# Next-group Q and gate weight rounding moved from ScalarE to casting DMAs on the GpSimd queue, with a new split schedule

A Trainium2 kernel in raw Bass, reviewed for correctness before it was run.

## The reference

~~~python
import numpy as np
import jax
import jax.numpy as jnp
def _softmax(x, axis=-1):
    return jax.nn.softmax(x, axis=axis)
def _gelu(x):
    return jax.nn.gelu(x, approximate=True)
def _silu(x):
    return jax.nn.silu(x)
def _sigmoid(x):
    return jax.nn.sigmoid(x)
def _layernorm(x, axis=-1, eps=1e-05):
    m = jnp.mean(x, axis=axis, keepdims=True)
    v = jnp.var(x, axis=axis, keepdims=True)
    return (x - m) / jnp.sqrt(v + eps)
def _scatter_add(tgt, idx, src, axis=0):
    return tgt.at[idx].add(src)
def _segment_sum(src, seg, n):
    return jax.ops.segment_sum(src, seg, n)
kernel_name = 'mk_adaln_d1_jaxref_r8_8339ff'
def setup_inputs(seed: int=0):
    np.random.seed(seed)
    _w = jnp.asarray
    def _L0_attn_setup():
        import jax, jax.numpy as jnp
        import numpy as np
        from jax import lax
        H, KVH, D, CHUNK = (32, 8, 128, 128)
        ROPE_THETA = 10000.0
        RMS_EPS = 1e-05
        def _rope_tables(L):
            inv_freq = 1.0 / ROPE_THETA ** (jnp.arange(0, D, 2, dtype=jnp.float32) / D)
            ang = jnp.arange(L, dtype=jnp.float32)[:, None] * inv_freq
            cos = jnp.concatenate([jnp.cos(ang), jnp.cos(ang)], axis=-1)[:, None, :]
            sin = jnp.concatenate([jnp.sin(ang), jnp.sin(ang)], axis=-1)[:, None, :]
            return (cos, sin)
        def _apply_rope(x, cos, sin):
            half = D // 2
            rot = jnp.concatenate([-x[..., half:], x[..., :half]], axis=-1)
            return x * cos + rot * sin
        key = jax.random.key(seed)
        ks = jax.random.split(key, 10)
        B, L, HID = (1, 512, 512)
        s = lambda fan: 1.0 / np.sqrt(fan)
        return {'hidden_states': jax.random.normal(ks[0], (B, L, HID), jnp.float32), 'Wq': jax.random.normal(ks[1], (H * D, HID), jnp.float32) * s(HID), 'Wk': jax.random.normal(ks[2], (KVH * D, HID), jnp.float32) * s(HID), 'Wv': jax.random.normal(ks[3], (KVH * D, HID), jnp.float32) * s(HID), 'Wo': jax.random.normal(ks[4], (HID, H * D), jnp.float32) * s(H * D), 'Wg': jax.random.normal(ks[5], (H * D, HID), jnp.float32) * (s(HID) * 2 ** (-2.5)), 'Win': jax.random.normal(ks[6], (H, HID), jnp.float32) * s(HID), 'dt_bias': jnp.zeros((H,), jnp.float32), 'A_log_bias': jnp.log(jax.random.uniform(ks[7], (H,), jnp.float32, 1.0, 16.0)), 'gnorm_w': jnp.ones((D,), jnp.float32)}
    _L0_attn_in = _L0_attn_setup()
    def _L0_ffn_setup():
        import jax, jax.numpy as jnp
        import numpy as np
        HIDDEN = 512
        INTER = 1376
        key = jax.random.key(seed)
        k0, k1, k2, k3 = jax.random.split(key, 4)
        scale_h = 1.0 / np.sqrt(HIDDEN)
        scale_i = 1.0 / np.sqrt(INTER)
        return {'x': jax.random.normal(k0, (4, 32, HIDDEN), dtype=jnp.float32), 'w_gate': jax.random.normal(k1, (INTER, HIDDEN), dtype=jnp.float32) * scale_h, 'w_up': jax.random.normal(k2, (INTER, HIDDEN), dtype=jnp.float32) * scale_h, 'w_down': jax.random.normal(k3, (HIDDEN, INTER), dtype=jnp.float32) * scale_i}
    _L0_ffn_in = _L0_ffn_setup()
    _L0_c = _w((lambda *s: np.random.randn(*s).astype(np.float32) * 0.05)(4, 512))
    _L0_wmod = _w((lambda *s: np.random.randn(*s).astype(np.float32) * 0.05)(512, 6 * 512) * 512 ** (-0.5))
    _d = {'L0_attn_hidden_states': _L0_attn_in['hidden_states'], 'L0_attn_Wq': _L0_attn_in['Wq'], 'L0_attn_Wk': _L0_attn_in['Wk'], 'L0_attn_Wv': _L0_attn_in['Wv'], 'L0_attn_Wo': _L0_attn_in['Wo'], 'L0_attn_Wg': _L0_attn_in['Wg'], 'L0_attn_Win': _L0_attn_in['Win'], 'L0_attn_dt_bias': _L0_attn_in['dt_bias'], 'L0_attn_A_log_bias': _L0_attn_in['A_log_bias'], 'L0_attn_gnorm_w': _L0_attn_in['gnorm_w'], 'L0_ffn_w_gate': _L0_ffn_in['w_gate'], 'L0_ffn_w_up': _L0_ffn_in['w_up'], 'L0_ffn_w_down': _L0_ffn_in['w_down'], 'L0_c': _L0_c, 'L0_wmod': _L0_wmod}
    _x0 = _d['L0_attn_hidden_states']
    _d['L0_attn_hidden_states'] = jax.random.normal(jax.random.fold_in(jax.random.key(seed), 1), (4, 256, 512), dtype=_x0.dtype)
    del _x0
    return _d
def reference(L0_attn_hidden_states, L0_attn_Wq, L0_attn_Wk, L0_attn_Wv, L0_attn_Wo, L0_attn_Wg, L0_attn_Win, L0_attn_dt_bias, L0_attn_A_log_bias, L0_attn_gnorm_w, L0_ffn_w_gate, L0_ffn_w_up, L0_ffn_w_down, L0_c, L0_wmod):
    def _L0_attn_ref(hidden_states, Wq, Wk, Wv, Wo, Wg, Win, dt_bias, A_log_bias, gnorm_w):
        import jax, jax.numpy as jnp
        import numpy as np
        from jax import lax
        H, KVH, D, CHUNK = (32, 8, 128, 128)
        ROPE_THETA = 10000.0
        RMS_EPS = 1e-05
        def _rope_tables(L):
            inv_freq = 1.0 / ROPE_THETA ** (jnp.arange(0, D, 2, dtype=jnp.float32) / D)
            ang = jnp.arange(L, dtype=jnp.float32)[:, None] * inv_freq
            cos = jnp.concatenate([jnp.cos(ang), jnp.cos(ang)], axis=-1)[:, None, :]
            sin = jnp.concatenate([jnp.sin(ang), jnp.sin(ang)], axis=-1)[:, None, :]
            return (cos, sin)
        def _apply_rope(x, cos, sin):
            half = D // 2
            rot = jnp.concatenate([-x[..., half:], x[..., :half]], axis=-1)
            return x * cos + rot * sin
        B, L, HID = hidden_states.shape
        NC = L // CHUNK
        q = (hidden_states @ Wq.T).reshape(B, L, H, D)
        k = (hidden_states @ Wk.T).reshape(B, L, KVH, D)
        v = (hidden_states @ Wv.T).reshape(B, L, KVH, D)
        cos, sin = _rope_tables(L)
        q = _apply_rope(q, cos, sin)
        k = _apply_rope(k, cos, sin)
        k = jnp.repeat(k, H // KVH, axis=2)
        v = jnp.repeat(v, H // KVH, axis=2)
        dt = jax.nn.softplus(hidden_states @ Win.T + dt_bias)
        A = -jnp.exp(A_log_bias)
        g = dt * A
        def chunked(t):
            return t.transpose(0, 2, 1, 3).reshape(B, H, NC, CHUNK, D)
        qc, kc = (chunked(q), chunked(k))
        xc = chunked(v * dt[..., None])
        gc = g.transpose(0, 2, 1).reshape(B, H, NC, CHUNK)
        G = jnp.cumsum(gc, axis=-1)
        scores = jnp.einsum('bhnid,bhnjd->bhnij', qc, kc)
        idx = jnp.arange(CHUNK)
        causal = idx[:, None] >= idx[None, :]
        decay = jnp.where(causal, jnp.exp(G[..., :, None] - G[..., None, :]), 0.0)
        y_intra = jnp.einsum('bhnij,bhnjd->bhnid', scores * decay, xc)
        Glast = G[..., -1:]
        k_dec = kc * jnp.exp(Glast - G)[..., None]
        cstates = jnp.einsum('bhnjd,bhnje->bhnde', k_dec, xc)
        chunk_decay = jnp.exp(G[..., -1])
        def step(state, inp):
            dec, cs = inp
            return (state * dec + cs, state)
        init = jnp.zeros((B, H, D, D), hidden_states.dtype)
        _, prev = lax.scan(step, init, (chunk_decay.transpose(2, 0, 1)[..., None, None], cstates.transpose(2, 0, 1, 3, 4)))
        prev = prev.transpose(1, 2, 0, 3, 4)
        y_inter = jnp.einsum('bhnid,bhnde->bhnie', qc * jnp.exp(G)[..., None], prev)
        y = (y_intra + y_inter).reshape(B, H, L, D).transpose(0, 2, 1, 3)
        rms = jnp.sqrt(jnp.mean(jnp.square(y), axis=-1, keepdims=True) + RMS_EPS)
        y = y / rms * gnorm_w
        gate = (hidden_states @ Wg.T).reshape(B, L, H, D)
        y = y * (gate * jax.nn.sigmoid(gate))
        return y.reshape(B, L, H * D) @ Wo.T
    def _L0_ffn_ref(x, w_gate, w_up, w_down):
        import jax, jax.numpy as jnp
        import numpy as np
        HIDDEN = 512
        INTER = 1376
        gate = jax.nn.silu(jnp.einsum('bsh,ih->bsi', x, w_gate))
        up = jnp.einsum('bsh,ih->bsi', x, w_up)
        return jnp.einsum('bsi,hi->bsh', gate * up, w_down)
    x = L0_attn_hidden_states
    mod = (_silu(L0_c) @ L0_wmod).reshape(L0_c.shape[0], 6, 1, -1)
    sa, ca, ga, sb, cb, gb = (mod[:, 0], mod[:, 1], mod[:, 2], mod[:, 3], mod[:, 4], mod[:, 5])
    ga = (2 * (ga >= 0) - 1) * jnp.maximum(jnp.abs(ga), 0.25)
    gb = (2 * (gb >= 0) - 1) * jnp.maximum(jnp.abs(gb), 0.25)
    h = _layernorm(x, axis=-1) * (1 + ca) + sa
    x = x + ga * _L0_attn_ref(h, L0_attn_Wq, L0_attn_Wk, L0_attn_Wv, L0_attn_Wo, L0_attn_Wg, L0_attn_Win, L0_attn_dt_bias, L0_attn_A_log_bias, L0_attn_gnorm_w)
    h = _layernorm(x, axis=-1) * (1 + cb) + sb
    x = x + gb * _L0_ffn_ref(h, L0_ffn_w_gate, L0_ffn_w_up, L0_ffn_w_down)
    return x
_drawn_inputs = setup_inputs
def setup_inputs(seed=0):
    import zlib
    import numpy as np
    out = dict(_drawn_inputs(seed))
    spreads = {'L0_attn_dt_bias': (0.0, 0.1), 'L0_attn_gnorm_w': (1.0, 0.2)}
    factors = {}
    for name, (base, spread) in spreads.items():
        noise = np.random.default_rng([zlib.crc32(name.encode()), seed]).standard_normal(out[name].shape)
        drawn = base * np.exp(spread * noise) if base else spread * noise
        out[name] = jnp.asarray(drawn.astype(out[name].dtype))
    for name, factor in factors.items():
        out[name] = (out[name] * factor).astype(out[name].dtype)
    return out
~~~

## The kernel before

This version passed the check below.

Parts that the change does not touch are left out, as marked.

~~~python
import math
from contextlib import ExitStack
import concourse.bass as bass
from concourse import mybir
ALU = mybir.AluOpType
ACT = mybir.ActivationFunctionType
F32 = mybir.dt.float32
F32R = mybir.dt.float32r
P = 128
B, L, HID = 4, 256, 512
H, KVH, D = 32, 8, 128
CHUNK = 128
INTER = 1376
EPS = 1e-5
GRP = H // KVH
KT = HID // P
NT = B * L // P
CPB = L // CHUNK
IT = -(-INTER // P)
HALF = B * L // 2
assert CHUNK == P and D == P and CPB == 2 and HALF == 512 and GRP == 4 and NT == 8
C_ID, C_COST, C_SINT, C_COS, C_SIN, C_TRI, C_SEL, C_END = 0, 128, 384, 640, 896, 1152, 1280, 1288
LANE = 32
EXP_CAP = 1e18
MASKED = -1e30
DT_FLOOR = 1e-20
POOL_TILES = 5
FIRST_W = 2
W_ORDER = list(range(IT)) + list(range(FIRST_W))
FFN = [(i, it, half) for i, it in enumerate(W_ORDER)
       for half in ((0,) if i < FIRST_W else (1,) if i >= IT else (0, 1))]
LAST_OF = {i: max(e for e, f in enumerate(FFN) if f[0] == i) for i in range(len(W_ORDER))}
EARLY_E = 3
POOL_W = 3
TILE = 4 * HID
LN_SETS = ((0, 2), (2, 2), (4, 2), (6, 1), (7, 1))
POOL_SETS = 2
D_FIRST = 3
SERIES, INNER = (13, 11, 9, 7, 5, 3), 3
CHAIN_ABS = 3
CHAIN_SQUARE = CHAIN_ABS + 4
CHAIN_G = CHAIN_SQUARE + 1 + len(SERIES) + 4
CHAIN_DIFF = CHAIN_G + 1
CHAIN_END = CHAIN_DIFF + 2
GUARD_END = 4
SA, CA, GA, SB, CB, GB = range(6)
MODS = (SA, CA, GA, GB, SB, CB)
def split_hi(engine, hi, full):
    return engine.tensor_copy(hi, full)
def split_lo(engine, lo, full, hi):
    return engine.tensor_tensor(lo, full, hi.bitcast(F32), ALU.subtract)
def three_products(pe, out, w_hi, w_lo, x_hi, x_lo, first, last):
    pe.matmul(out, w_hi, x_hi, start=first, stop=False)
    pe.matmul(out, w_hi, x_lo, start=False, stop=False)
    return pe.matmul(out, w_lo, x_hi, start=False, stop=last)
def build(nc, x_in, cT_in, wmod_in, wq_in, wg_in, wkv_in, wo_in, win_in, rows_in, gnorm_in,
          wgu_in, wd_in, cst_in, out):
    modrow = nc.dram_tensor("modrow", (2, B * HID), F32, kind="Internal").ap()
    gT_dram = nc.dram_tensor("gT_dram", (H, B * L), F32, kind="Internal").ap()
    with ExitStack() as outer:
        place = {}
        def sb(name, shape, dt=F32, side=None):
            tensor = outer.enter_context(nc.sbuf_tensor(name, shape, dt, side=side))
            place[name] = nc.sbuf_top if side else nc.sbuf_base - 4 * math.prod(shape[1:])
            return tensor
        cst = sb("cst", [P, C_TRI])
# ... lines 67 to 76 left out
        layer(nc, outer, place, cst, x1, hT_hi, hT_lo, tok, modT, gnorm, ident, modrow, gT_dram,
              x_in, cT_in, wmod_in, wq_in, wg_in, wkv_in, wo_in, win_in, rows_in,
              gnorm_in, cst_in, wgu_in, wd_in, out, norm_rows, raw_pair)
class Norm:
    def __init__(self, ctx, nc, rows, x1, hT_hi, hT_lo, shift, scale, ident, banks, hf):
        def sem(name):
            return ctx.enter_context(nc.semaphore(name))
# ... lines 84 to 95 left out
        self.hi_done = sem("hi_done")
        self.lo_done = [sem(f"lo_done_{n}") for n in ("dve", "pool")]
    def vector_stats(self, dve, t):
        nc = self.nc
# ... lines 100 to 141 left out
    def vector_split_lo(self, dve, b):
        hi, lo = self.hT_hi[:, :, b * L:(b + 1) * L], self.hT_lo[:, :, b * L:(b + 1) * L]
        dve.wait_ge(self.hi_done, b + 1)
        split_lo(self.nc.vector, lo, self.hf[:, b % 2], hi).then_inc(self.lo_done[0], 1)
    def pool_split_lo(self, pool, b):
        hi, lo = self.hT_hi[:, :, b * L:(b + 1) * L], self.hT_lo[:, :, b * L:(b + 1) * L]
        pool.wait_ge(self.hi_done, b + 1)
        split_lo(self.nc.gpsimd, lo, self.hf[:, b % 2], hi).then_inc(self.lo_done[1], 1)
def layer(nc, ctx, place, cst, x1, hT_hi, hT_lo, tok, modT, gnorm, ident, modrow, gT_dram,
          x_in, cT_in, wmod_in, wq_in, wg_in, wkv_in, wo_in, win_in, rows_in,
          gnorm_in, cst_in, wgu_in, wd_in, out, norm_rows, raw_pair):
    with ExitStack() as inner:
        def sb(name, shape, dt=F32, side=None):
            tensor = ctx.enter_context(nc.sbuf_tensor(name, shape, dt, side=side))
            place[name] = nc.sbuf_top if side else nc.sbuf_base - 4 * math.prod(shape[1:])
            return tensor
        def over(name, shape, dt, address):
            return nc.alloc_sbuf_tensor_at(name, shape, dt, offset=address)
        def sem(name):
            return ctx.enter_context(nc.semaphore(name))
        wq_hi, wq_lo = (sb(n, [P, GRP, KT, D], F32R) for n in ("wq_hi", "wq_lo"))
        wg_hi, wg_lo = (sb(n, [P, GRP, KT, D], F32R) for n in ("wg_hi", "wg_lo"))
        wo_hi, wo_lo = (sb(n, [P, GRP, HID], F32R, "right") for n in ("wo_hi", "wo_lo"))
        wkv_hi, wkv_lo = (sb(n, [P, KT, 2 * D], F32R, "right") for n in ("wkv_hi", "wkv_lo"))
# ... lines 166 to 190 left out
        pairs = [ctx.enter_context(nc.psum_tensor(n, [P, 2, HALF], F32)) for n in ("ps_q_gt", "ps_kv_x", "ps_s_y", "ps_ss_o")]
# ... lines 192 to 221 left out
        sq_whole = over("sq_whole", [P, HALF], F32, place["sq_sum"])
        w_hi, w_lo = (over(n, [P, 2, KT, 2 * P], F32R, place[at])
                      for n, at in (("wgu_hi", "wq_hi"), ("wgu_lo", "wq_lo")))
        raw_w = [raw_pair, over("raw_gu", [P, KT, 2 * P], F32, place["sg"] + 2 * TILE)]
        hf2 = over("hf2", [P, 2, KT, L], F32, place["wg_hi"])
        xn2 = over("xn2", [P, 4, HID], F32, place["wg_lo"])
        prod = [raw[:].rearrange("p k d -> p (k d)") for raw in (raw_q, raw_g)]
# ... lines 229 to 232 left out
        homes = [c for n in ("sig", "q_cos", "q_sin", "wkv_lo", "wkv_hi") for c in cells_of[n]] \
            + qT_at[0:2] + [c for n in ("wo_lo", "wo_hi") for c in cells_of[n]] + qT_at[4:8] + sg_at[4:8] \
            + cells_of["dec"] + qT_at[2:4] + sg_at[0:2]
        assert place["dec"] + 20 * TILE <= place["sig"] and place["q_sin"] == place["sig"] + 2 * TILE
        a_hi, a_lo = {}, {}
        for e, (i, it, half) in enumerate(FFN):
# ... lines 239 to 243 left out
        raw_d += [raw_w[i % 2][:, j:j + 2].rearrange("p k n -> p (k n)")
                  for i in (len(W_ORDER) - 2, len(W_ORDER) - 1) for j in (0, 2)]
        D_AT_ONCE = len(raw_d) - 4
        d_hi = [over(f"d_hi{i}", [P, HID], F32R, place["wg_hi"] + i * TILE) for i in range(D_FIRST)]
        d_lo = [over(f"d_lo{i}", [P, HID], F32R, place["wg_lo"] + i * TILE) for i in range(D_FIRST)]
        for i in range(IT - D_FIRST):
            d_hi.append(hT_hi[:].rearrange("p k n -> p (k n)")[:, i * HID:(i + 1) * HID])
            d_lo.append(hT_lo[:].rearrange("p k n -> p (k n)")[:, i * HID:(i + 1) * HID])
        d_hi, d_lo = ([d if i >= D_FIRST else d[:] for i, d in enumerate(half)] for half in (d_hi, d_lo))
        res = [over(f"res{i}", [P, HID], F32, place[n] + D_FIRST * TILE)
               for i, n in enumerate(("wg_hi", "wg_lo"))]
        stats, mv, var, rstd = norm_rows
        cosT = cst[:, C_COST:C_COST + L].unsqueeze(1).broadcast_to([P, 2, L])
        sinT = cst[:, C_SINT:C_SINT + L].unsqueeze(1).broadcast_to([P, 2, L])
        cos_k = cst[:, C_COS:C_COS + L].rearrange("p (c d) -> p c d", c=CPB)
        sin_k = cst[:, C_SIN:C_SIN + L].rearrange("p (c d) -> p c d", c=CPB)
        wh_loaded = sem("wh_loaded")
        kv_loaded = sem("kv_loaded")
        wo_loaded = sem("wo_loaded")
        dec_loaded = sem("dec_loaded")
        wh_hi_done = sem("wh_hi_done")
        wh_split = sem("wh_split")
        kv_hi_done = sem("kv_hi_done")
        kv_split = sem("kv_split")
        wo_hi_done = sem("wo_hi_done")
        wo_late_hi = sem("wo_late_hi")
        wo_late = sem("wo_late")
        wo_split = sem("wo_split")
        q_ready = sem("q_ready")
        g_ready = sem("g_ready")
        kv_ready = sem("kv_ready")
        kt_ready = sem("kt_ready")
        s_ready = sem("s_ready")
        y_ready = sem("y_ready")
        x_ready = sem("x_ready")
        ss_ready = sem("ss_ready")
        o_ready = sem("o_ready")
        swap_done = sem("swap_done")
        qsin_done = sem("qsin_done")
        qcos_done = sem("qcos_done")
        rope_done = sem("rope_done")
        esig_done = sem("esig_done")
        cap_done = sem("cap_done")
# ... lines 287 to 348 left out
        xa_loaded = [sem(f"xa_loaded{i}") for i in range(3)]
        scaled = [sem(f"scaled_{n}") for n in ("pool", "dve")]
        residual = [sem(f"residual_{n}") for n in ("pool", "dve")]
        stats2_done = sem("stats2_done")
        mv2_done = sem("mv2_done")
# ... lines 354 to 359 left out
        hi2_done = sem("hi2_done")
        lo2_done = [sem(f"lo2_done_{n}") for n in ("pool", "dve")]
        w_loaded = [sem(f"wgu_loaded{i}") for i in range(2)]
        whi_done = sem("whi_done")
        wlo_done = [sem(f"wlo_done_{n}") for n in ("pool", "dve")]
        gate_ready = sem("gate_ready")
        up_ready = sem("up_ready")
# ... lines 367 to 385 left out
        def group_slice(g, b, size):
            g = g + 1 if b == B - 1 else g
            return bass.ds(g * size, size)
        def groups(engine, step, between):
            with engine.Fori(0, KVH - 1) as g:
                for t in range(NT):
                    step(g, t, True, True, True)
            for t in range(4):
                step(KVH - 1, t, True, True, False)
                between(t)
        def scale_sum(engine, who, t):
            engine.tensor_tensor(x1[:, t], x1[:, t], grow[:, t // CPB], ALU.mult)\
                .then_inc(scaled[who], 1)
        def add_x(engine, queue, who, t, n):
            queue.wait_ge(scaled[1 if t >= 3 else 0], t - 2 if t >= 3 else t + 1)
            queue.wait_ge(xa_loaded[0 if t < 2 else 1 if t < 6 else 2], 16 * (2 if t < 2 else 1))
            engine.tensor_tensor(x1[:, t], x1[:, t], x_again[t], ALU.add).then_inc(residual[who], 1)
        def down_bank(t):
            return (ps_s, ps_y)[t % 2]
        @block.sync
        def _(sp):
            def load_mod(m):
                sp.dma_start(wmod[m], wmod_in[m]).then_inc(mod_loaded[m], 16)
            def load_head(g, j, first=False):
                if not first:
                    sp.wait_ge(wh_split, g * 4 + j)
                sp.dma_start(raw_q[:], wq_in[bass.ds(g * 4 + j, 1)].rearrange("o p k d -> (o p) k d"))\
                    .then_inc(wh_loaded, 16)
                sp.dma_start(raw_g[:], wg_in[bass.ds(g * 4 + j, 1)].rearrange("o p k d -> (o p) k d"))\
                    .then_inc(wh_loaded, 16)
            def load_kv(g):
                sp.dma_start(raw_kv[:], wkv_in[bass.ds(g, 1)].rearrange("o p k d -> (o p) k d"))\
# ... lines 418 to 464 left out
            sp.wait_ge(rows_stored, 32)
            def step(g, t, project, next_batch, next_group):
                if t % 2 == 0 and next_batch:
                    sp.wait_ge(prob_done, g * 8 + (t + 1))
# ... lines 469 to 524 left out
        def _(pe):
            def q_block(g, t, first=False):
                half, j = (t // 4 + 1) % 2, t % 4
                gw = g + 1 if t >= 4 else g
# ... lines 529 to 535 left out
                last.then_inc(q_ready, 1)
            def g_block(g, t, k_from, k_to, first=False):
                half, j = (t // 4 + 1) % 2, t % 4
                if k_from == 0 and not first:
# ... lines 540 to 544 left out
                if k_to == KT:
                    last.then_inc(g_ready, 1)
            def kv_chunk(g, b, c):
                bn = (b + 1) % B
# ... lines 549 to 579 left out
            def mod_rows(m):
                pe.wait_ge(mod_loaded[m], 16)
                for k in range(KT):
                    nc.tensor.matmul(ps_rows[m][k * LANE:(k + 1) * LANE], silu_c[:, k], wmod[m][:, k],
                                     start=True, stop=True).then_inc(rows_ready, 1)
            def mod_turn(slot):
                pe.wait_ge(rows_copied, slot + 1)
# ... lines 587 to 672 left out
            def scores(g, t):
# ... lines 674 to 676 left out
                nc.tensor.matmul(ps_s.rearrange("p (h i) -> p h i", h=GRP),
                                 kT[:, b % 2, c * P:(c + 1) * P], qT[:, half, :, rows_of(t)],
                                 start=True, stop=True).then_inc(s_ready, 1)
            def y_product(g, t):
                b, c = t // 2, t % 2
# ... lines 682 to 693 left out
            def cross_scores(g, t):
                b, half = t // 2, t // 4
                nc.tensor.matmul(ps_x.rearrange("p (h i) -> p h i", h=GRP),
                                 kT[:, b % 2, 0:P], qT[:, half, :, rows_of(t + 1)],
                                 start=True, stop=True).then_inc(x_ready, 1)
            def square_sum(g, t):
                pe.wait_ge(sqhi_done, g * 8 + (t + 1))
                pe.wait_ge(sqlo_done, g * 8 + (t + 1))
                nc.tensor.matmul(ps_ss, ones[:], sq_parts[:], start=True, stop=True)\
                    .then_inc(ss_ready, 1)
            def step(g, t, project, next_batch, next_group):
                b, c = t // 2, t % 2
                scores(g, t)
# ... lines 707 to 748 left out
            def ln_turn(s):
                first, count = LN_SETS[s]
                pe.wait_ge(xn2_done, first + count)
                if s == 1:
                    pe.wait_ge(hf2_done, 1)
# ... lines 754 to 847 left out
        def _(act):
            def swap(g, t, first=False):
                act.wait_ge(q_ready, g * 8 + (t + 5))
                if not first:
# ... lines 852 to 854 left out
            def exp_gate(g, t):
                act.wait_ge(g_ready, g * 8 + (t + 5))
                nc.scalar.activation(sig[:], ps_g, ACT.Exp, scale=-1.0).then_inc(esig_done, 1)
            def sigmoid(g, t):
# ... lines 859 to 890 left out
            def copy_rows(n):
# ... lines 892 to 894 left out
                nc.scalar.activation(mod_part[n % 2], ps_rows[MODS[n]], ACT.Copy).then_inc(rows_copied, 1)
            def split_head_hi(g, j):
                act.wait_ge(wh_loaded, g * 128 + 32 * (j + 1))
                nc.scalar.activation(wq_hi[:, j], raw_q[:], ACT.Copy)
                nc.scalar.activation(wg_hi[:, j], raw_g[:], ACT.Copy).then_inc(wh_hi_done, 1)
            def split_kv_hi(g):
                act.wait_ge(kv_loaded, g * 16 + 16)
# ... lines 902 to 927 left out
            norm.scalar_modulate(act, 0)
            split_head_hi(0, 0)
            norm.scalar_modulate(act, 1)
            copy_rows(2)
            norm.scalar_rstd(act, 1)
            split_head_hi(0, 1)
            copy_rows(3)
            copy_v(0, -1)
            norm.scalar_modulate(act, 2)
            copy_zT(0)
            norm.scalar_modulate(act, 3)
            swap(0, -4, True)
            split_head_hi(0, 2)
            exp_gate(0, -4)
            copy_kT(0, -1)
# ... lines 943 to 947 left out
            copy_rows(4)
            split_head_hi(0, 3)
            swap(0, -3)
            sigmoid(0, -3)
# ... lines 952 to 979 left out
                act.wait_ge(ss_ready, g * 8 + (t + 1))
                nc.scalar.activation(rms[:], ps_ss, ACT.Ln, bias=eps_col[:], scale=1.0 / D)\
                    .then_inc(lnss_done, 1)
                act.wait_ge(lnss_done, g * 8 + (t + 1))
                nc.scalar.activation(rms[:], rms[:], ACT.Exp, scale=-0.5).then_inc(rms_done, 1)
            def split_o_hi(g):
                act.wait_ge(o_ready, g * 8 + 1)
                act.wait_ge(wo_loaded, g * 16 + 16)
                nc.scalar.activation(wo_hi[:, 0:2], raw_o[:, 0:2], ACT.Copy).then_inc(wo_hi_done, 1)
            def split_late_o_hi(g):
                nc.scalar.activation(wo_hi[:, 2:4], raw_o[:, 2:4], ACT.Copy).then_inc(wo_late_hi, 1)
            def split_prob_hi(g, t):
                act.wait_ge(prob_done, g * 8 + (t + 1))
                nc.scalar.activation(prob_hi[:], prob[:], ACT.Copy).then_inc(phi_done, 1)
            def split_z_hi(g, t):
                act.wait_ge(z_done, g * 8 + (t + 1))
                nc.scalar.activation(z_hi[:], z[:], ACT.Copy).then_inc(zhi_done, 1)
            def step(g, t, project, next_batch, next_group):
                b, c = t // 2, t % 2
                swap(g, t)
                squares(g, t)
                if next_group and 1 <= t <= GRP:
                    split_head_hi(g + 1, t - 1)
                if next_group and t == GRP + 1:
                    split_kv_hi(g + 1)
                round_squares(g, t)
                if c == 1:
                    copy_kT(g, b)
                decays(g, t + 1)
                if t == 0:
                    split_o_hi(g)
                exp_gate(g, t)
                if t == 0:
                    split_late_o_hi(g)
                if c == 0:
                    sigmoid(g, t)
                    copy_v(g, b)
                    inverse_rms(g, t)
                    split_prob_hi(g, t + 1)
                    split_z_hi(g, t)
                    exp_g(g, b)
                else:
                    inverse_rms(g, t)
                    split_prob_hi(g, t + 1)
# ... lines 1024 to 1035 left out
            def split_w_hi(i):
                act.wait_ge(w_loaded[i % 2], 16 * (i // 2 + 1))
                if i >= 2:
                    act.wait_ge(up_ready, LAST_OF[i - 2] + 1)
                nc.scalar.activation(w_hi[:, i % 2], raw_w[i % 2][:], ACT.Copy).then_inc(whi_done, 1)
            def ln_rstd(s):
                first, count = LN_SETS[s]
                span = slice(first, first + count)
                act.wait_ge(var2_done, s + 1)
                nc.scalar.activation(var[:, span], var[:, span], ACT.Ln).then_inc(lnvar2_done, 1)
                act.wait_ge(lnvar2_done, s + 1)
                nc.scalar.activation(rstd[:, span], var[:, span], ACT.Exp, scale=-0.5).then_inc(rstd2_done, 1)
            def ln_modulate(s):
                first, count = LN_SETS[s]
                b = first // CPB
                act.wait_ge(turned2, s + 1)
                if s >= 2:
                    act.wait_ge(lo2_done[0 if s < POOL_SETS + 2 else 1], s - 1 if s < POOL_SETS + 2 else s - 1 - POOL_SETS)
                bank = (pairs[0], pairs[0], pairs[1], ps_s.unsqueeze(1), ps_y.unsqueeze(1))[s]
                for k in range(KT):
# ... lines 1056 to 1078 left out
            def split_d_hi(k):
                act.wait_ge(d_loaded[0 if k < D_AT_ONCE else 1 + (k - D_AT_ONCE) // 2],
                            16 * D_AT_ONCE if k < D_AT_ONCE else 32)
                nc.scalar.activation(d_hi[k], raw_d[k][:] if k < D_AT_ONCE else raw_d[k], ACT.Copy)\
                    .then_inc(dhi_done, 1)
            groups(act, step, lambda t: None)
# ... lines 1085 to 1124 left out
            ln_rstd(4)
            ln_modulate(3)
            ffn_exp(2)
            ln_modulate(4)
            split_w_hi(3)
            ffn_sigmoid(2)
            ffn_hi(2)
            for e in range(EARLY_E, len(FFN)):
                i, it, half = FFN[e]
                ffn_silu(e)
                if e > EARLY_E and e == LAST_OF[i - 1] + 1 and i + 1 < len(W_ORDER):
                    split_w_hi(i + 1)
                ffn_hi(e)
                if e == len(FFN) - 4:
                    for k in range(D_FIRST):
                        split_d_hi(k)
            act.wait_ge(up_ready, len(FFN))
            for k in range(D_FIRST, IT):
                split_d_hi(k)
        @block.vector
        def _(dve):
            def split_head_lo_g(g, j):
                dve.wait_ge(wh_hi_done, g * 4 + (j + 1))
                split_lo(nc.vector, wg_lo[:, j], raw_g[:], wg_hi[:, j])
            def split_head_lo_q(g, j):
                split_lo(nc.vector, wq_lo[:, j], raw_q[:], wq_hi[:, j]).then_inc(wh_split, 1)
            def split_head_lo(g, j):
                split_head_lo_g(g, j)
                split_head_lo_q(g, j)
            def split_kv_lo(g):
                dve.wait_ge(kv_hi_done, g + 1)
                split_lo(nc.vector, wkv_lo[:], raw_kv[:], wkv_hi[:]).then_inc(kv_split, 1)
            def split_o_lo(g):
                dve.wait_ge(wo_hi_done, g + 1)
                split_lo(nc.vector, wo_lo[:, 0:2], raw_o[:, 0:2], wo_hi[:, 0:2]).then_inc(wo_split, 1)
            def copy_scalars(g, b, first=False):
                t0 = (b + 1) % B * CPB
                if first:
                    dve.wait_ge(chain, CHAIN_END)
                nc.vector.tensor_copy(scal[:, t0:t0 + CPB],
                                      tok[:, t0:t0 + CPB, :, group_slice(g, b, GRP)])\
                    .then_inc(scal_done, 1)
            def split_v_lo(g, b):
                bn = (b + 1) % B
                dve.wait_ge(v_done, g * 4 + (b + 2))
                ps_v = ps_kv.rearrange("p (c d) -> p c d", c=CPB)[:, :, D:2 * D]
                split_lo(nc.vector, v_lo[:, bn % 2], ps_v, v_hi[:, bn % 2]).then_inc(vlo_done, 1)
            def rotate_k(g, b, t=0):
                ps_k = ps_kv.rearrange("p (c d) -> p c d", c=CPB)
# ... lines 1174 to 1226 left out
            def softplus_series(part):
                if part == 0:
                    dve.wait_ge(chain, CHAIN_SQUARE)
                    nc.vector.tensor_scalar(zq, zs2, 1.0 / 15, None, ALU.mult).then_inc(chain, 1)
                    dve.wait_ge(chain, CHAIN_SQUARE + 1)
                for n in range(INNER) if part == 0 else range(INNER, len(SERIES)):
                    odd = SERIES[n]
                    nc.vector.scalar_tensor_tensor(zq, zq, 1.0 / odd, zs2, ALU.add, ALU.mult)\
# ... lines 1235 to 1338 left out
            state_weight()
            copy_scalars(0, -1, True)
            gate(0, -2)
            rotate_q_cos(0, -1)
# ... lines 1343 to 1366 left out
            def gated_y(g, t):
                half = t // 4
                dve.wait_ge(zlo_done, g * 8 + (t + 1))
                dve.wait_ge(sg_done, g * 8 + (4 * half + 4))
                nc.vector.tensor_tensor(z[:], ps_y.rearrange("p (h i) -> p h i", h=GRP),
                                        sg[:, half, :, rows_of(t)], ALU.mult).then_inc(zz_done, 1)
                dve.wait_ge(sqhi_done, g * 8 + (t + 1))
                split_lo(nc.vector, sq_parts[64:128], sq_sum[:], sq_parts[0:64]).then_inc(sqlo_done, 1)
            def split_prob_lo(g, t, tail=False):
                if tail:
                    dve.wait_ge(prob_done, g * 8 + (t + 1))
                    split_hi(nc.vector, prob_hi[:], prob[:]).then_inc(phi_done, 1)
                dve.wait_ge(phi_done, g * 8 + (t + 1))
                split_lo(nc.vector, prob_lo[:], prob[:], prob_hi[:]).then_inc(plo_done, 1)
            def normed_z(g, t):
                dve.wait_ge(zz_done, g * 8 + (t + 1))
                dve.wait_ge(rms_done, g * 8 + (t + 1))
                nc.vector.tensor_tensor(z[:], z[:], rms[:].rearrange("p (h i) -> p h i", h=GRP),
                                        ALU.mult).then_inc(z_done, 1)
            def split_z_lo(g, t):
                dve.wait_ge(zhi_done, g * 8 + (t + 2))
                split_lo(nc.vector, z_lo[:], z[:], z_hi[:]).then_inc(zlo_done, 1)
            def step(g, t, project, next_batch, next_group):
                b, c = t // 2, t % 2
                heads, keys = next_group and 1 <= t <= GRP, next_group and t == GRP + 1
                gate(g, t - 1)
                if c == 1:
                    split_v_lo(g, b)
                    rotate_k(g, b, t)
                rotate_q_cos(g, t)
                if c == 0:
                    cross_probabilities(g, t)
                sum_squares(g, t)
                rotate_q_add(g, t)
                gated_y(g, t)
                add_out(g, t)
                if heads:
                    split_head_lo_g(g + 1, t - 1)
                    split_head_lo_q(g + 1, t - 1)
                if keys:
                    split_kv_lo(g + 1)
                if c == 0:
                    copy_scalars(g, b)
                if t == 0:
                    split_o_lo(g)
                if c == 0:
                    cap(g, t)
                probabilities(g, t + 1)
                if c == 1:
                    cap(g, t)
                normed_z(g, t)
                split_prob_lo(g, t + 1)
                split_z_lo(g, t)
            def gate_y(g, t):
                dve.wait_ge(sq_done, g * 8 + (t + 1))
                dve.wait_ge(zlo_done, g * 8 + (t + 1))
                dve.wait_ge(sg_done, g * 8 + 8)
                nc.vector.tensor_tensor(z[:], ps_y.rearrange("p (h i) -> p h i", h=GRP),
                                        sg[:, 1, :, rows_of(t)], ALU.mult).then_inc(zz_done, 1)
            def ln_stats(t):
                if t < POOL_TILES:
                    dve.wait_ge(residual[0], t + 1)
                else:
                    dve.wait_ge(residual[1], t - POOL_TILES + 1)
                nc.vector.bn_stats(stats[:, t], x1[:, t]).then_inc(stats2_done, 1)
# ... lines 1432 to 1441 left out
            def ln_variance(s):
                first, count = LN_SETS[s]
                span = slice(first, first + count)
                dve.wait_ge(mv2_done, first + count)
                nc.vector.tensor_scalar(var[:, span], mv[:, span, 1], EPS, None, ALU.add).then_inc(var2_done, 1)
            def ln_normalise(s):
                first, count = LN_SETS[s]
                dve.wait_ge(rstd2_done, s + 1)
                if s >= 2:
                    dve.wait_ge(turned2, s - 1)
                for t in range(first, first + count):
                    nc.vector.tensor_scalar(xn2[:, t % 4], x1[:, t], mv[:, t, 0:1], rstd[:, t:t + 1],
                                            ALU.subtract, ALU.mult).then_inc(xn2_done, 1)
            def ln_cut(s):
                first, count = LN_SETS[s]
                return slice(first * P, (first + count) * P), hf2[:, s % 2, :, 0:count * P]
            def ln_hi(s):
                at, full = ln_cut(s)
# ... lines 1460 to 1467 left out
            def split_w_lo(i):
                dve.wait_ge(whi_done, i + 1)
                split_lo(nc.vector, w_lo[:, i % 2], raw_w[i % 2][:], w_hi[:, i % 2]).then_inc(wlo_done[1], 1)
            def ffn_cap(e):
                dve.wait_ge(fexp_done, e + 1)
# ... lines 1473 to 1485 left out
            def split_d_lo(k):
                dve.wait_ge(dhi_done, k + 1)
                split_lo(nc.vector, d_lo[k], raw_d[k][:] if k < D_AT_ONCE else raw_d[k], d_hi[k])\
                    .then_inc(dlo_done, 1)
            probabilities(0, 0)
            split_prob_lo(0, 0, True)
            groups(dve, step, lambda t: None)
            g = KVH - 1
# ... lines 1494 to 1564 left out
            for e in range(EARLY_E, len(FFN)):
                i, it, half = FFN[e]
                ffn_prod(e)
                if e > EARLY_E and e == LAST_OF[i - 1] + 1 and i + 1 < len(W_ORDER):
                    split_w_lo(i + 1)
                ffn_lo(e)
# ... lines 1571 to 1574 left out
                split_d_lo(k)
            dve.wait_ge(gb_loaded, 16)
            for t in range(NT):
                dve.wait_ge(down_ready, t + 1)
                if t >= 2:
                    dve.wait_ge(out_stored[t % 2], 16 * (t // 2))
                nc.vector.tensor_tensor(res[t % 2][:], down_bank(t), grow[:, t // CPB], ALU.mult)\
                    .then_inc(res_scaled, 1)
                dve.wait_ge(res_scaled, t + 1)
                nc.vector.tensor_tensor(res[t % 2][:], res[t % 2][:], x1[:, t], ALU.add).then_inc(res_done, 1)
        @block.gpsimd
        def _(pool):
            def mask(g, b):
                cells = dec[:, (b + 1) % 2].rearrange("p h c i -> p (h c) i")
                pool.wait_ge(expg_done, g * 4 + (b + 2))
                nc.gpsimd.tensor_tensor(cells, cells,
                                        future[:].unsqueeze(1).broadcast_to([P, GRP * CPB, CHUNK]),
                                        ALU.add).then_inc(mask_done, 1)
            def split_late_o(g):
                pool.wait_ge(wo_late_hi, g + 1)
                split_lo(nc.gpsimd, wo_lo[:, 2:4], raw_o[:, 2:4], wo_hi[:, 2:4]).then_inc(wo_late, 1)
            def rotate_q_sin(g, t):
                pool.wait_ge(swap_done, g * 8 + (t + 5))
                q2 = q_sin[:].rearrange("p (b i) -> p b i", b=2)
                nc.gpsimd.tensor_tensor(q2, q2, sinT, ALU.mult).then_inc(qsin_done, 1)
            nc.gpsimd.memset(silu_c, 0.0).then_inc(silu_zero, 1)
            nc.gpsimd.memset(eps_col[:], EPS)
            nc.gpsimd.memset(future[:], 0.0).then_inc(future_done, 1)
            nc.gpsimd.memset(ones[:].bitcast(F32), 1.0).then_inc(ones_done, 1)
            nc.gpsimd.memset(wo_hi[:].bitcast(F32), 0.0)
            nc.gpsimd.memset(wo_lo[:, 0:2].bitcast(F32), 0.0).then_inc(wo_split, 1)
            nc.gpsimd.memset(wo_lo[:, 2:4].bitcast(F32), 0.0).then_inc(wo_late, 1)
            nc.gpsimd.memset(z_hi[:].bitcast(F32), 0.0).then_inc(zhi_done, 1)
            nc.gpsimd.memset(z_lo[:].bitcast(F32), 0.0).then_inc(zlo_done, 1)
            pool.wait_ge(future_done, 1)
            nc.gpsimd.affine_select(out=future[:], in_=future[:], compare_op=ALU.is_ge, fill=MASKED,
                                    base=0, pattern=[[1, CHUNK]], channel_multiplier=-1)\
                .then_inc(future_done, 1)
            for b in range(B // 2, B):
                norm.pool_split_lo(pool, b)
            pool.wait_ge(tables_loaded, 16)
            for t in range(-4, 0):
                rotate_q_sin(0, t)
            def step(g, t, project, next_batch, next_group):
                b, c = t // 2, t % 2
                if project:
                    rotate_q_sin(g, t)
                if t == 0:
                    split_late_o(g)
                if c == 0 and next_batch:
                    mask(g, b)
            def residual_tile(t):
                pool.wait_ge(ga_loaded, 16)
                if t < 3:
                    pool.wait_ge(sums_done, KVH * NT - (NT - 1) + t + 1)
                    scale_sum(nc.gpsimd, 0, t)
                add_x(nc.gpsimd, pool, 0, t, t)
            def split_w_lo(i):
                pool.wait_ge(whi_done, i + 1)
                split_lo(nc.gpsimd, w_lo[:, i % 2], raw_w[i % 2][:], w_hi[:, i % 2]).then_inc(wlo_done[0], 1)
            def ln_lo(s):
                first, count = LN_SETS[s]
                at, full = slice(first * P, (first + count) * P), hf2[:, s % 2, :, 0:count * P]
                pool.wait_ge(hi2_done, s + 1)
                split_lo(nc.gpsimd, hT_lo[:, :, at], full, hT_hi[:, :, at]).then_inc(lo2_done[0], 1)
            def between(t):
                if t in (1, 2):
                    residual_tile(t - 1)
            groups(pool, step, between)
            residual_tile(2)
            split_w_lo(0)
# ... lines 1646 to 1652 left out
def constants():
# ... lines 1654 to 1656 left out
    cst[:, C_SEL:C_SEL + B] = np.tile(np.eye(LANE)[:, 0:B], (P // LANE, 1))
# ... lines 1658 to 1667 left out
def kernel(L0_attn_hidden_states, L0_attn_Wq, L0_attn_Wk, L0_attn_Wv, L0_attn_Wo, L0_attn_Wg,
# ... lines 1669 to 1673 left out
    def f(a):
        return np.asarray(a)
    def heads(w):
        w = f(w)
        return w.reshape(w.shape[0] // D, D, KT, P).transpose(0, 3, 2, 1)
# ... lines 1679 to 1681 left out
    arrays = {
        "x_in": f(L0_attn_hidden_states).reshape(NT, P, HID),
        "cT_in": f(L0_c).reshape(B, KT, P).transpose(2, 1, 0).reshape(P, KT * B),
        "wmod_in": f(L0_wmod).reshape(KT, P, 6, HID).transpose(2, 1, 0, 3),
        "wq_in": heads(L0_attn_Wq),
        "wg_in": heads(L0_attn_Wg),
        "wkv_in": np.concatenate([heads(L0_attn_Wk), heads(L0_attn_Wv)], axis=3),
        "wo_in": f(L0_attn_Wo).reshape(HID, KVH, GRP, D).transpose(1, 3, 2, 0),
        "win_in": np.pad(f(L0_attn_Win).reshape(H, KT, P).transpose(2, 1, 0),
                         ((0, 0), (0, 0), (0, P - H))),
        "rows_in": np.stack([f(L0_attn_dt_bias), f(L0_attn_A_log_bias)]),
        "gnorm_in": f(L0_attn_gnorm_w).reshape(P, 1),
        "wgu_in": np.concatenate([heads(wg), heads(wu)], axis=3),
        "wd_in": wd.T.reshape(IT, P, HID),
        "cst_in": constants(),
    }
    nc = bacc.Bacc("TRN2", target_bir_lowering=False, num_devices=1)
    arrays = {name: np.ascontiguousarray(a) for name, a in arrays.items()}
    args = {name: nc.dram_tensor(name, a.shape, F32, kind="ExternalInput").ap()
            for name, a in arrays.items()}
    out = nc.dram_tensor("out", (NT, P, HID), F32, kind="ExternalOutput").ap()
# ... lines 1703 to 1706 left out
~~~

## The change

For every group after the first, the rounded float32r halves of the Q and gate weights no longer come from ScalarE copies. GpSimd issues casting DMAs from DRAM straight into `wq_hi` and `wg_hi` once the old head's products are done. VectorE still forms the low halves from the float32 copies that the sync queue loads. The low splits move to steps 2, 3, 4 and 6 through `HEAD_AT`, which gives the DMAs time to land.

~~~diff
--- before.py
+++ after.py
@@ -35,8 +35,9 @@
 TILE = 4 * HID
 LN_SETS = ((0, 2), (2, 2), (4, 2), (6, 1), (7, 1))
 POOL_SETS = 2
 D_FIRST = 3
+HEAD_AT = {2: 0, 3: 1, 4: 2, 6: 3}
 SERIES, INNER = (13, 11, 9, 7, 5, 3), 3
 CHAIN_ABS = 3
 CHAIN_SQUARE = CHAIN_ABS + 4
 CHAIN_G = CHAIN_SQUARE + 1 + len(SERIES) + 4
@@ -261,8 +262,9 @@
         kv_loaded = sem("kv_loaded")
         wo_loaded = sem("wo_loaded")
         dec_loaded = sem("dec_loaded")
         wh_hi_done = sem("wh_hi_done")
+        wh_rounded = sem("wh_rounded")
         wh_split = sem("wh_split")
         kv_hi_done = sem("kv_hi_done")
         kv_split = sem("kv_split")
         wo_hi_done = sem("wo_hi_done")
@@ -997,10 +999,8 @@
             def step(g, t, project, next_batch, next_group):
                 b, c = t // 2, t % 2
                 swap(g, t)
                 squares(g, t)
-                if next_group and 1 <= t <= GRP:
-                    split_head_hi(g + 1, t - 1)
                 if next_group and t == GRP + 1:
                     split_kv_hi(g + 1)
                 round_squares(g, t)
                 if c == 1:
@@ -1142,15 +1142,19 @@
             for k in range(D_FIRST, IT):
                 split_d_hi(k)
         @block.vector
         def _(dve):
-            def split_head_lo_g(g, j):
-                dve.wait_ge(wh_hi_done, g * 4 + (j + 1))
+            def split_head_lo_g(g, j, first=False):
+                if first:
+                    dve.wait_ge(wh_hi_done, j + 1)
+                else:
+                    dve.wait_ge(wh_loaded, g * 128 + 32 * (j + 1))
+                    dve.wait_ge(wh_rounded, g * 128 + (32 * (j + 1) - 128))
                 split_lo(nc.vector, wg_lo[:, j], raw_g[:], wg_hi[:, j])
             def split_head_lo_q(g, j):
                 split_lo(nc.vector, wq_lo[:, j], raw_q[:], wq_hi[:, j]).then_inc(wh_split, 1)
             def split_head_lo(g, j):
-                split_head_lo_g(g, j)
+                split_head_lo_g(g, j, True)
                 split_head_lo_q(g, j)
             def split_kv_lo(g):
                 dve.wait_ge(kv_hi_done, g + 1)
                 split_lo(nc.vector, wkv_lo[:], raw_kv[:], wkv_hi[:]).then_inc(kv_split, 1)
@@ -1387,9 +1391,9 @@
                 dve.wait_ge(zhi_done, g * 8 + (t + 2))
                 split_lo(nc.vector, z_lo[:], z[:], z_hi[:]).then_inc(zlo_done, 1)
             def step(g, t, project, next_batch, next_group):
                 b, c = t // 2, t % 2
-                heads, keys = next_group and 1 <= t <= GRP, next_group and t == GRP + 1
+                heads, keys = next_group and t in HEAD_AT, next_group and t == GRP + 1
                 gate(g, t - 1)
                 if c == 1:
                     split_v_lo(g, b)
                     rotate_k(g, b, t)
@@ -1400,10 +1404,10 @@
                 rotate_q_add(g, t)
                 gated_y(g, t)
                 add_out(g, t)
                 if heads:
-                    split_head_lo_g(g + 1, t - 1)
-                    split_head_lo_q(g + 1, t - 1)
+                    split_head_lo_g(g + 1, HEAD_AT[t])
+                    split_head_lo_q(g + 1, HEAD_AT[t])
                 if keys:
                     split_kv_lo(g + 1)
                 if c == 0:
                     copy_scalars(g, b)
@@ -1592,8 +1596,13 @@
                                         ALU.add).then_inc(mask_done, 1)
             def split_late_o(g):
                 pool.wait_ge(wo_late_hi, g + 1)
                 split_lo(nc.gpsimd, wo_lo[:, 2:4], raw_o[:, 2:4], wo_hi[:, 2:4]).then_inc(wo_late, 1)
+            def load_rounded(g, j):
+                pool.wait_ge(g_ready, g * 8 + (j - 3))
+                for w_hi, w_in in ((wq_hi, wq_in), (wg_hi, wg_in)):
+                    nc.gpsimd.dma_start(w_hi[:, j], w_in[bass.ds(g * 4 + j, 1)].rearrange("o p k d -> (o p) k d"))\
+                        .then_inc(wh_rounded, 16)
             def rotate_q_sin(g, t):
                 pool.wait_ge(swap_done, g * 8 + (t + 5))
                 q2 = q_sin[:].rearrange("p (b i) -> p b i", b=2)
                 nc.gpsimd.tensor_tensor(q2, q2, sinT, ALU.mult).then_inc(qsin_done, 1)
@@ -1618,8 +1627,10 @@
             def step(g, t, project, next_batch, next_group):
                 b, c = t // 2, t % 2
                 if project:
                     rotate_q_sin(g, t)
+                if next_group and 1 <= t <= GRP:
+                    load_rounded(g + 1, t - 1)
                 if t == 0:
                     split_late_o(g)
                 if c == 0 and next_batch:
                     mask(g, b)
~~~

## The check

The check is the build for the chip, then a run in the instruction-level simulator with its race detector on. The run must end, and the outputs must be finite and agree with the reference within bounds. The ways it can end:

A. it passes
B. a data race: two accesses to the same memory (SBUF, PSUM or DRAM) that nothing orders, a PSUM bank conflict among them
C. a semaphore race: a wait that different increments can meet, or an increment or clear that is not ordered with a wait and can change what the wait sees
D. deadlock or hang: instructions wait on each other for ever, whether the build finds the cycle, the simulator stops, or the run times out
E. NaN or inf turns up in an output or on the way
F. wrong values: finite, but they differ from the reference by more than the check allows
G. a read of memory that was never written or still holds another tile's data, or an access out of bounds
H. the build refuses the kernel: no space, an operand or instruction that the hardware rules do not allow, or a check of the builder such as low-precision accumulation
I. the chip stops the program with an error

## The review, before the run

**Legality of the new DMA.** `w_hi[:, j]` is [P, KT, D], and the rearranged source is the same shape. A float32r destination counts as a cast, and a cast DMA must be issued from GpSimd, as it is here. The low half is still `raw - hi`, so the three-product scheme keeps its numerics.

**Overwriting `wq_hi[:, j]` and `wg_hi[:, j]`.** `load_rounded(g+1, j)` waits for `g_ready` ≥ (g+1)·8 + j − 3 = 8g + j + 5. `exp_gate` uses that same value for `g_block(g, j)`, the last use of head j by group g. `rotate_q_sin(g, j+1)`, earlier in the same Pool step, also implies that `q_block(g, j+1)` is done. VectorE's earlier reads of the high halves precede PE through `wh_split`. Safe.

**Overwriting `wg_lo` and `wq_lo`.** VectorE waits for `wh_rounded`, whose DMA was issued after the `g_ready` wait. PE's old reads are therefore ordered, provided that wait really means head j's own DMAs.

**Raw buffers.** VectorE now waits for `wh_loaded` itself, at 128g + 32(j+1), the same count ScalarE used. `load_head` waits for `wh_split` before it reuses `raw_q` and `raw_g`, so at most one head's raw loads are in flight. Safe.

**Group 0.** `split_head_lo` passes `True` and waits for `wh_hi_done` at j + 1. ScalarE still makes those four increments. Safe, assuming the omitted prologue uses that wrapper.

**Deadlock.** Heads 0 to 3 are split at VectorE steps 2, 3, 4 and 6. The visible counts place `q_block(g, 4+j)` at steps 4 to 7, so each split comes earlier. Pool issues the DMAs at steps 1 to 4, also earlier. The sync queue runs later than before, but the visible waits show no cycle. Its omitted load order leaves some doubt.

**Counts on `wh_rounded`.** Each head makes two DMAs of 16, so 32. VectorE waits for 128g + 32(j+1) − 128, that is 32, 64, 96, 128 for group 1. The totals are right.

**Which increments meet those waits.** This place deserves the least trust. All heads share one semaphore, and the thresholds are partial sums of it.

- Head 0's DMAs are issued in Pool step 1, and head 1's in Pool step 2.
- Pool's conditions for head 1 are `swap_done` for step 2 and `g_ready` ≥ 8g + 6.
- The first comes from ScalarE at the start of step 2, the second from PE late in step 1. At most they imply that VectorE finished step 1.
- VectorE first waits for head 0 in its own step 2, after `add_out(g, 2)`.

Pool never waits for `wh_rounded`, nor for the `wh_split` of the head just loaded. Nothing therefore orders completion of head 0's DMAs before the issue of head 1's. The same holds between heads 1 and 2 (VectorE step 3, Pool step 3) and heads 2 and 3 (VectorE step 4, Pool step 4).

A wait for 32 can thus be met by part of head 0's 32 increments plus some of head 1's. The Trainium skill's DMA page describes this case: two DMAs in flight on one semaphore can fill an earlier threshold through the later one's engine completions. It asks for one semaphore per in-flight slot, and says that sharing a queue does not order completions.

The rest of the kernel avoids the pattern. `wh_loaded` is serialised by `wh_split`. `xa_loaded` waits for both loads of its first pair. `w_loaded` alternates two semaphores, and `d_loaded` waits for whole batches. The new semaphore has neither a serialising wait nor one semaphore per head.

In the simulated timing the DMA would probably land in time, so values could be correct. The race detector should still object to the ambiguous wait. A report as a data race on `wg_hi` is the nearest alternative.

**Across groups.** Head 3's wait is for the whole group total at step 6. The next group's first load follows VectorE's later progress, so that boundary is closed.

Chances: A 11%, B 7%, C 73%, D 4%, E 0.5%, F 1%, G 0.5%, H 2.5%, I 0.5%.

Forecast: C

## The result

The version failed with a semaphore race.

~~~text
SemaphoreRace: DVE (I-3906) waits for semaphore $116 wh_rounded >= 32, which can be met by Pool (I-4755) (incremented it to 16), Pool (I-4756) (incremented it to 32) and also by Pool (I-4770) (incremented it to 48), Pool (I-4771) (incremented it to 64): on hardware the wait may pass after either.
~~~

## The repair

A later version passed the same check. Against the failing version:

~~~diff
--- before.py
+++ after.py
@@ -257,19 +257,19 @@
         cosT = cst[:, C_COST:C_COST + L].unsqueeze(1).broadcast_to([P, 2, L])
         sinT = cst[:, C_SINT:C_SINT + L].unsqueeze(1).broadcast_to([P, 2, L])
         cos_k = cst[:, C_COS:C_COS + L].rearrange("p (c d) -> p c d", c=CPB)
         sin_k = cst[:, C_SIN:C_SIN + L].rearrange("p (c d) -> p c d", c=CPB)
         wh_loaded = sem("wh_loaded")
         kv_loaded = sem("kv_loaded")
         wo_loaded = sem("wo_loaded")
         dec_loaded = sem("dec_loaded")
         wh_hi_done = sem("wh_hi_done")
-        wh_rounded = sem("wh_rounded")
+        wh_rounded = [sem(f"wh_rounded{i}") for i in range(2)]
         wh_split = sem("wh_split")
         kv_hi_done = sem("kv_hi_done")
         kv_split = sem("kv_split")
         wo_hi_done = sem("wo_hi_done")
         wo_late_hi = sem("wo_late_hi")
         wo_late = sem("wo_late")
         wo_split = sem("wo_split")
         q_ready = sem("q_ready")
         g_ready = sem("g_ready")
@@ -1142,19 +1142,19 @@
             for k in range(D_FIRST, IT):
                 split_d_hi(k)
         @block.vector
         def _(dve):
             def split_head_lo_g(g, j, first=False):
                 if first:
                     dve.wait_ge(wh_hi_done, j + 1)
                 else:
                     dve.wait_ge(wh_loaded, g * 128 + 32 * (j + 1))
-                    dve.wait_ge(wh_rounded, g * 128 + (32 * (j + 1) - 128))
+                    dve.wait_ge(wh_rounded[j % 2], g * 64 + (32 * (j // 2 + 1) - 64))
                 split_lo(nc.vector, wg_lo[:, j], raw_g[:], wg_hi[:, j])
             def split_head_lo_q(g, j):
                 split_lo(nc.vector, wq_lo[:, j], raw_q[:], wq_hi[:, j]).then_inc(wh_split, 1)
             def split_head_lo(g, j):
                 split_head_lo_g(g, j, True)
                 split_head_lo_q(g, j)
             def split_kv_lo(g):
                 dve.wait_ge(kv_hi_done, g + 1)
                 split_lo(nc.vector, wkv_lo[:], raw_kv[:], wkv_hi[:]).then_inc(kv_split, 1)
@@ -1593,21 +1593,22 @@
                 pool.wait_ge(expg_done, g * 4 + (b + 2))
                 nc.gpsimd.tensor_tensor(cells, cells,
                                         future[:].unsqueeze(1).broadcast_to([P, GRP * CPB, CHUNK]),
                                         ALU.add).then_inc(mask_done, 1)
             def split_late_o(g):
                 pool.wait_ge(wo_late_hi, g + 1)
                 split_lo(nc.gpsimd, wo_lo[:, 2:4], raw_o[:, 2:4], wo_hi[:, 2:4]).then_inc(wo_late, 1)
             def load_rounded(g, j):
                 pool.wait_ge(g_ready, g * 8 + (j - 3))
+                pool.wait_ge(wh_split, g * 4 + (j - 1))
                 for w_hi, w_in in ((wq_hi, wq_in), (wg_hi, wg_in)):
                     nc.gpsimd.dma_start(w_hi[:, j], w_in[bass.ds(g * 4 + j, 1)].rearrange("o p k d -> (o p) k d"))\
-                        .then_inc(wh_rounded, 16)
+                        .then_inc(wh_rounded[j % 2], 16)
             def rotate_q_sin(g, t):
                 pool.wait_ge(swap_done, g * 8 + (t + 5))
                 q2 = q_sin[:].rearrange("p (b i) -> p b i", b=2)
                 nc.gpsimd.tensor_tensor(q2, q2, sinT, ALU.mult).then_inc(qsin_done, 1)
             nc.gpsimd.memset(silu_c, 0.0).then_inc(silu_zero, 1)
             nc.gpsimd.memset(eps_col[:], EPS)
             nc.gpsimd.memset(future[:], 0.0).then_inc(future_done, 1)
             nc.gpsimd.memset(ones[:].bitcast(F32), 1.0).then_inc(ones_done, 1)
             nc.gpsimd.memset(wo_hi[:].bitcast(F32), 0.0)
~~~

## Why

The fault lies in two places that share one semaphore. `load_rounded` ends each of its two DMAs with `.then_inc(wh_rounded, 16)`, so every head adds 32. `split_head_lo_g` waits with `dve.wait_ge(wh_rounded, g * 128 + (32 * (j + 1) - 128))`. For g = 1 the thresholds for heads 0 to 3 are 32, 64, 96 and 128. These are partial sums of a counter that all heads feed.

The message fits this by count. A wait for 32 occurs only at g = 1, j = 0. The increments to 16 and 32 are the first two on the semaphore, so they are head 0's pair, issued in Pool step 1 of the first trip. The increments to 48 and 64 are the third and fourth, head 1's pair from Pool step 2.

VectorE reaches its wait for head 0 only in its step 2, because `HEAD_AT` maps step 2 to head 0. Before issuing head 1, Pool waits for `g_ready` and, through `rotate_q_sin`, for `swap_done`. No visible line makes it wait for head 0's DMAs to complete or for VectorE to pass its wait. Both pairs can therefore be outstanding when VectorE waits for 32. Which completions make up the 32 is then open: 16 + 12 from head 0 and 4 from head 1 would also reach it.

The semaphore totals are right and the target buffers are free. Only the identity of the increments is undefined.

The repair has two parts that work together:

- `wh_rounded` becomes two semaphores chosen by `j % 2`. Adjacent heads no longer count on the same one. The new threshold, `g * 64 + (32 * (j // 2 + 1) - 64)`, gives 32 for heads 0 and 1 of group 1, 64 for heads 2 and 3, and 96 for head 0 of group 2.
- `pool.wait_ge(wh_split, g * 4 + (j - 1))` holds a head's load until VectorE has split the head two before it. Splitting head (g, j) brings `wh_split` to 4g + j + 1, so this value means that head j − 2 is done. For j = 0 or 1 it is head 2 or 3 of the previous group, which has the same parity. Each semaphore then has at most one head in flight.

This cures the fault. A threshold can be met only when both DMAs of its own head are complete. The two DMAs of one head still share a semaphore, which is harmless because the wait is for their full sum.

The new wait alone, with one semaphore, would not be enough by this count, since it still allows two adjacent heads in flight (not run). A single semaphore with a wait for g·4 + j would serialise the heads fully (not run).

The sources and destinations of the casting DMAs, the removed ScalarE copies and the `first` parameter are unchanged by the repair and are not the fault. `HEAD_AT` is also unchanged. Its lag between load and split (one step for heads 0 to 2, two for head 3) helps leave room for the next load, but whether an earlier split would have avoided the report was not run.

The evidence leaves two things open. The message names only heads 0 and 1, so races between later heads were not shown. Nor is it shown whether the two semaphores would pass without the added wait. Parts of the PE and ScalarE code that might order heads of one parity are left out.

## On a chip

It could do harm on a chip. The Trainium skill's DMA page says that each participating engine adds its own increment as its share lands, and reports stale data on trn2 when two DMAs in flight shared a semaphore. By the code, VectorE could then subtract an old part of `wg_hi` or `wq_hi` before the new bytes arrive, giving a low half that does not match; how often the timing would allow this is not shown.

## The review in hindsight

The forecast and its cause were right. The deciding step was to go past the totals, which it found correct, and ask which increments can meet each threshold: "All heads share one semaphore, and the thresholds are partial sums of it." It then placed the issue of head 1 in Pool step 2 and the wait for head 0 in VectorE step 2, and noted that Pool waits for neither `wh_rounded` nor the split of the head just loaded. The tool's message names those two heads by its values 32, 48 and 64.

Comparing the new semaphore with `wh_loaded`, which `wh_split` serialises, pointed to what was missing. The repair supplies both of the remedies it mentioned, in partial form: two semaphores and a lagging wait on `wh_split`.

Its further claim that the same holds between heads 1 and 2 and between heads 2 and 3 is neither confirmed nor refuted, because only the first race was reported.

## What to carry to other kernels

When loads move to a DMA queue that runs ahead of its consumer, correct totals are not enough. For each wait, list every increment that can land before that wait passes and check that no later DMA can fill the threshold. Give each in-flight slot its own semaphore, and make the issuer wait for the consumer before it reuses that slot's semaphore. With n semaphores in rotation, the issuer's wait must cover the load n places back.
